# Seeding of the DMA completion semaphores for the stage stores, the x2d store and the expert output stores, with their wait counts

A Trainium2 kernel in raw Bass, reviewed for correctness before it was run.

## The reference

~~~python
import numpy as np
import jax
import jax.numpy as jnp
def _softmax(x, axis=-1):
    return jax.nn.softmax(x, axis=axis)
def _gelu(x):
    return jax.nn.gelu(x, approximate=True)
def _silu(x):
    return jax.nn.silu(x)
def _sigmoid(x):
    return jax.nn.sigmoid(x)
def _layernorm(x, axis=-1, eps=1e-05):
    m = jnp.mean(x, axis=axis, keepdims=True)
    v = jnp.var(x, axis=axis, keepdims=True)
    return (x - m) / jnp.sqrt(v + eps)
def _scatter_add(tgt, idx, src, axis=0):
    return tgt.at[idx].add(src)
def _segment_sum(src, seg, n):
    return jax.ops.segment_sum(src, seg, n)
kernel_name = 'mk_decoder_postln_d1_seqx_r4_0fdf3f'
def setup_inputs(seed: int=0):
    np.random.seed(seed)
    _w = jnp.asarray
    def _rec_inputs():
        import jax
        import jax.numpy as jnp
        _rk = jax.random.key(seed)
        x = -0.0002928 + 1 * jax.random.normal(jax.random.fold_in(_rk, 1), (8, 512, 256), jnp.float32)
        _lenS = 512 - jax.random.randint(jax.random.fold_in(_rk, 7), (8,), 0, max(1, 512 // 4) + 1, jnp.int32)
        _lenS2 = 1024 - jax.random.randint(jax.random.fold_in(_rk, 8), (8,), 0, max(1, 1024 // 4) + 1, jnp.int32)
        _ctx_512P = jax.random.normal(jax.random.fold_in(_rk, 11), (8, 16, 128), jnp.float32)
        _ctx_512c = jax.random.dirichlet(jax.random.fold_in(_rk, 511), 0.3 * jnp.ones((16,), jnp.float32), (8, 1024))
        _ctx_512t = jnp.einsum('bsk,bkd->bsd', _ctx_512c, _ctx_512P)
        _ctx_512t = _ctx_512t * jax.lax.rsqrt(jnp.mean(jnp.square(_ctx_512t)) + 1e-12) * 0.953939
        ctx_512 = 0.00222621 + 0.99962 * (_ctx_512t + 0.3 * jax.random.normal(jax.random.fold_in(_rk, 611), (8, 1024, 128), jnp.float32))
        return (x, ctx_512)
    x, ctx_512 = _rec_inputs()
    def _L0_attn_setup():
        import jax, jax.numpy as jnp
        import numpy as np
        import math
        B, N, DIM = (4, 1024, 256)
        HEADS, DHEAD, NRF = (16, 64, 64)
        STAB = 1e-06
        def _phi(t, RF):
            return jax.nn.relu(jnp.einsum('bhnd,hdr->bhnr', t, RF))
        key = jax.random.key(seed)
        k1, k2, k3, k4 = jax.random.split(key, 4)
        x = jax.random.normal(k1, (B, N, DIM), dtype=jnp.float32)
        W_qkv = jax.random.normal(k2, (DIM, 3 * HEADS * DHEAD), dtype=jnp.float32) * (1.0 / math.sqrt(DIM))
        RF = jax.random.normal(k3, (HEADS, DHEAD, NRF), dtype=jnp.float32) / math.sqrt(NRF)
        W_out = jax.random.normal(k4, (HEADS * DHEAD, DIM), dtype=jnp.float32) * (1.0 / math.sqrt(HEADS * DHEAD))
        b_out = jnp.zeros((DIM,), dtype=jnp.float32)
        return {'x': x, 'W_qkv': W_qkv, 'RF': RF, 'W_out': W_out, 'b_out': b_out}
    _L0_attn_all = _L0_attn_setup()
    _L0_attn_in = {k: v for k, v in _L0_attn_all.items() if k in ('W_qkv', 'RF', 'W_out', 'b_out')}
    del _L0_attn_all
    def _L0_xattn_setup():
        import jax, jax.numpy as jnp
        import numpy as np
        B, T, TC, C, CC, H = (2, 512, 128, 256, 128, 16)
        D = C // H
        def _heads(t):
            b, l, _ = t.shape
            return t.reshape(b, l, H, D).transpose(0, 2, 1, 3)
        key = jax.random.key(seed)
        ks = jax.random.split(key, 18)
        w = lambda k, i, o: jax.random.normal(k, (i, o), jnp.float32) / np.sqrt(i).astype(np.float32)
        return {'x': jax.random.normal(ks[0], (B, T, C), jnp.float32), 'cross_input': jax.random.normal(ks[1], (B, TC, CC), jnp.float32), 'Wk': w(ks[2], C, C), 'bk': jnp.zeros((C,), jnp.float32), 'Wq': w(ks[3], C, C), 'bq': jnp.zeros((C,), jnp.float32), 'Wv': w(ks[4], C, C), 'bv': jnp.zeros((C,), jnp.float32), 'Wck': w(ks[5], CC, C), 'bck': jnp.zeros((C,), jnp.float32), 'Wcq': w(ks[6], C, C), 'bcq': jnp.zeros((C,), jnp.float32), 'Wcv': w(ks[7], CC, C), 'bcv': jnp.zeros((C,), jnp.float32), 'Wp': w(ks[8], C, C), 'bp': jnp.zeros((C,), jnp.float32)}
    _L0_xattn_all = _L0_xattn_setup()
    _L0_xattn_in = {k: v for k, v in _L0_xattn_all.items() if k in ('Wk', 'bk', 'Wq', 'bq', 'Wv', 'bv', 'Wck', 'bck', 'Wcq', 'bcq', 'Wcv', 'bcv', 'Wp', 'bp')}
    del _L0_xattn_all
    def _L0_ffn_setup():
        import jax, jax.numpy as jnp
        import numpy as np
        B, S, D, H, E = (4, 512, 256, 1024, 8)
        key = jax.random.key(seed)
        ks = jax.random.split(key, 8)
        s_d = 1.0 / np.sqrt(D)
        s_h = 1.0 / np.sqrt(H)
        return {'x': jax.random.normal(ks[0], (B, S, D), dtype=jnp.float32), 'gate_w': jax.random.uniform(ks[1], (E, D), jnp.float32, -s_d, s_d), 'gate_b': jax.random.uniform(ks[2], (E,), jnp.float32, -s_d, s_d), 'w1': jax.random.uniform(ks[3], (E, H, D), jnp.float32, -s_d, s_d), 'b1': jax.random.uniform(ks[4], (E, H), jnp.float32, -s_d, s_d), 'w2': jax.random.uniform(ks[5], (E, D, H), jnp.float32, -s_h, s_h), 'b2': jax.random.uniform(ks[6], (E, D), jnp.float32, -s_h, s_h)}
    _L0_ffn_all = _L0_ffn_setup()
    _L0_ffn_in = {k: v for k, v in _L0_ffn_all.items() if k in ('gate_w', 'gate_b', 'w1', 'b1', 'w2', 'b2')}
    del _L0_ffn_all
    return {'x': x, 'ctx_512': ctx_512, 'L0_attn_W_qkv': _L0_attn_in['W_qkv'], 'L0_attn_RF': _L0_attn_in['RF'], 'L0_attn_W_out': _L0_attn_in['W_out'], 'L0_attn_b_out': _L0_attn_in['b_out'], 'L0_xattn_Wk': _L0_xattn_in['Wk'], 'L0_xattn_bk': _L0_xattn_in['bk'], 'L0_xattn_Wq': _L0_xattn_in['Wq'], 'L0_xattn_bq': _L0_xattn_in['bq'], 'L0_xattn_Wv': _L0_xattn_in['Wv'], 'L0_xattn_bv': _L0_xattn_in['bv'], 'L0_xattn_Wck': _L0_xattn_in['Wck'], 'L0_xattn_bck': _L0_xattn_in['bck'], 'L0_xattn_Wcq': _L0_xattn_in['Wcq'], 'L0_xattn_bcq': _L0_xattn_in['bcq'], 'L0_xattn_Wcv': _L0_xattn_in['Wcv'], 'L0_xattn_bcv': _L0_xattn_in['bcv'], 'L0_xattn_Wp': _L0_xattn_in['Wp'], 'L0_xattn_bp': _L0_xattn_in['bp'], 'L0_ffn_gate_w': _L0_ffn_in['gate_w'], 'L0_ffn_gate_b': _L0_ffn_in['gate_b'], 'L0_ffn_w1': _L0_ffn_in['w1'], 'L0_ffn_b1': _L0_ffn_in['b1'], 'L0_ffn_w2': _L0_ffn_in['w2'], 'L0_ffn_b2': _L0_ffn_in['b2']}
def reference(x, ctx_512, L0_attn_W_qkv, L0_attn_RF, L0_attn_W_out, L0_attn_b_out, L0_xattn_Wk, L0_xattn_bk, L0_xattn_Wq, L0_xattn_bq, L0_xattn_Wv, L0_xattn_bv, L0_xattn_Wck, L0_xattn_bck, L0_xattn_Wcq, L0_xattn_bcq, L0_xattn_Wcv, L0_xattn_bcv, L0_xattn_Wp, L0_xattn_bp, L0_ffn_gate_w, L0_ffn_gate_b, L0_ffn_w1, L0_ffn_b1, L0_ffn_w2, L0_ffn_b2):
    import jax
    import jax.numpy as jnp
    def _L0_attn_ref(x, W_qkv, RF, W_out, b_out):
        import jax, jax.numpy as jnp
        import numpy as np
        import math
        B, N, DIM = (4, 1024, 256)
        HEADS, DHEAD, NRF = (16, 64, 64)
        STAB = 1e-06
        def _phi(t, RF):
            return jax.nn.relu(jnp.einsum('bhnd,hdr->bhnr', t, RF))
        b, n, _ = x.shape
        qkv = x @ W_qkv
        q, k, v = jnp.split(qkv, 3, axis=-1)
        def to_heads(t):
            return t.reshape(b, n, HEADS, DHEAD).transpose(0, 2, 1, 3)
        q, k, v = (to_heads(q), to_heads(k), to_heads(v))
        phi_q = _phi(q, RF)
        phi_k = _phi(k, RF)
        kv = jnp.einsum('bhnr,bhnd->bhrd', phi_k, v)
        out = jnp.einsum('bhnr,bhrd->bhnd', phi_q, kv)
        k_sum = phi_k.sum(axis=2)
        normalizer = jnp.einsum('bhnr,bhr->bhn', phi_q, k_sum)[..., None] + STAB
        out = out / normalizer
        out = out.transpose(0, 2, 1, 3).reshape(b, n, HEADS * DHEAD)
        out = out @ W_out + b_out
        return out
    def _L0_xattn_ref(x, cross_input, Wk, bk, Wq, bq, Wv, bv, Wck, bck, Wcq, bcq, Wcv, bcv, Wp, bp):
        import jax, jax.numpy as jnp
        import numpy as np
        B, T, TC, C, CC, H = (2, 512, 128, 256, 128, 16)
        D = C // H
        def _heads(t):
            b, l, _ = t.shape
            return t.reshape(b, l, H, D).transpose(0, 2, 1, 3)
        scale = np.float32(1.0 / np.sqrt(D))
        q = _heads(x @ Wq + bq)
        k = _heads(x @ Wk + bk)
        v = _heads(x @ Wv + bv)
        att = jnp.einsum('bhqd,bhkd->bhqk', q, k) * scale
        causal = jnp.tril(jnp.ones((T, T), bool))
        att = jnp.where(causal[None, None], att, -jnp.inf)
        y = jnp.einsum('bhqk,bhkd->bhqd', jax.nn.softmax(att, axis=-1), v)
        qc = _heads(x @ Wcq + bcq)
        kc = _heads(cross_input @ Wck + bck)
        vc = _heads(cross_input @ Wcv + bcv)
        attc = jnp.einsum('bhqd,bhkd->bhqk', qc, kc) * scale
        y = y + jnp.einsum('bhqk,bhkd->bhqd', jax.nn.softmax(attc, axis=-1), vc)
        y = y.transpose(0, 2, 1, 3).reshape(x.shape[0], T, C)
        return y @ Wp + bp
    def _L0_ffn_ref(x, gate_w, gate_b, w1, b1, w2, b2):
        import jax, jax.numpy as jnp
        import numpy as np
        B, S, D, H, E = (4, 512, 256, 1024, 8)
        b, s, d = x.shape
        xf = x.reshape(-1, d)
        logits = xf @ gate_w.T + gate_b
        top1 = jnp.argmax(logits, axis=-1)
        out = jnp.zeros_like(xf)
        n_experts = w1.shape[0]
        for e in range(n_experts):
            h = jax.nn.relu(xf @ w1[e].T + b1[e])
            y = h @ w2[e].T + b2[e]
            out = out + jnp.where((top1 == e)[:, None], y, jnp.zeros((), y.dtype))
        return out.reshape(b, s, d)
    x = _layernorm(x + _L0_attn_ref(x, L0_attn_W_qkv, L0_attn_RF, L0_attn_W_out, L0_attn_b_out), axis=-1)
    x = _layernorm(x + _L0_xattn_ref(x, ctx_512, L0_xattn_Wk, L0_xattn_bk, L0_xattn_Wq, L0_xattn_bq, L0_xattn_Wv, L0_xattn_bv, L0_xattn_Wck, L0_xattn_bck, L0_xattn_Wcq, L0_xattn_bcq, L0_xattn_Wcv, L0_xattn_bcv, L0_xattn_Wp, L0_xattn_bp), axis=-1)
    x = _layernorm(x + _L0_ffn_ref(x, L0_ffn_gate_w, L0_ffn_gate_b, L0_ffn_w1, L0_ffn_b1, L0_ffn_w2, L0_ffn_b2), axis=-1)
    return x
_drawn_inputs = setup_inputs
def setup_inputs(seed=0):
    import zlib
    import numpy as np
    out = dict(_drawn_inputs(seed))
    spreads = {'L0_attn_b_out': (0.0, 0.1),
     'L0_xattn_bk': (0.0, 0.8),
     'L0_xattn_bq': (0.0, 0.1),
     'L0_xattn_bv': (0.0, 0.1),
     'L0_xattn_bck': (0.0, 0.8),
     'L0_xattn_bcq': (0.0, 0.1),
     'L0_xattn_bcv': (0.0, 0.1),
     'L0_xattn_bp': (0.0, 0.1)}
    factors = {'L0_ffn_b1': 4.01, 'L0_ffn_b2': 3.163}
    for name, (base, spread) in spreads.items():
        noise = np.random.default_rng([zlib.crc32(name.encode()), seed]).standard_normal(out[name].shape)
        drawn = base * np.exp(spread * noise) if base else spread * noise
        out[name] = jnp.asarray(drawn.astype(out[name].dtype))
    for name, factor in factors.items():
        out[name] = (out[name] * factor).astype(out[name].dtype)
    return out
~~~

## The kernel before

This version passed the check below.

Parts that the change does not touch are left out, as marked.

~~~python
import numpy as np
import concourse.bass as bass
from concourse import mybir
from contextlib import ExitStack
F32 = mybir.dt.float32
F32R = mybir.dt.float32r
BF16 = mybir.dt.bfloat16
I32 = mybir.dt.int32
U32 = mybir.dt.uint32
ALU = mybir.AluOpType
ACT = mybir.ActivationFunctionType
AX = mybir.AxisListType
P = 128
B, T, C = 8, 512, 256
NT = T // P
KC = C // P
LH, LD = 16, 64
LR = LH * LD
NPAIR = LH // 2
XH, XD = 16, 16
TC_, CC = 1024, 128
NTC = TC_ // P
E, HID = 8, 1024
NHC = HID // P
LN_EPS = 1e-5
STAB = 1e-6
SCALE = float(1.0 / np.sqrt(XD))
NEG = -1e30
KROW = 4 * XD
MROW = KROW
VW = XD + 1
JOBS = [("kf0", "D"), ("qf0", "A"), ("kf1", "D"), ("qf1", "A"), ("kf2", "D"), ("qf2", "A"), ("kf3", "D"),
# ... lines 33 to 37 left out
NJ = len(JOBS)
JN = {name: n for n, (name, _) in enumerate(JOBS)}
ACT_AT = {name: sum(w in "AB" for _, w in JOBS[:n + 1]) for n, (name, w) in enumerate(JOBS)}
DVE_AT = {name: sum(w in "DB" for _, w in JOBS[:n + 1]) for n, (name, w) in enumerate(JOBS)}
N_ACT, N_DVE = ACT_AT["gate"], DVE_AT["gate"]
STAGED = ["kc0", "kc1", "k", "q", "qc"]
STORES = {"kc0": 1, "kc1": 1, "k": 2, "q": 2, "qc": 2}
NSB = 3 + 2 * NT
SELF_MAX = [[(3, 0)], [(2, 0), (0, 384)], [(1, 0)]]
NE_ = 2 + NTC // 2
SELF_EXP = [[(0, 0), (1, 512), (3, 896)], [(2, 0)]]
S_PLAN = [3, 2, 2, 2, 2, 0]
HS = 4
HG = 4
# ... lines 52 to 71 left out
ORDER = heads_order()
RING = [e for e in ORDER if e[0] in ("bank", "maxima", "turn")]
RING_AT = {e: n for n, e in enumerate(RING)}
NRING, NRED = len(RING), sum(e[0] != "maxima" for e in RING)
RED_AT = {e: sum(f[0] != "maxima" for f in RING[:n + 1]) for n, e in enumerate(RING)}
WCOLS = 2 * 512
TILE = 256
TH = TILE // P
NTILE = -(-(B * T + E * (TILE - 1)) // TILE) // 2 * 2
MAXT = B * T // TILE
assert NTILE * TILE >= B * T + E * (TILE - 1) - (TILE - 1)
def decoder(nc, x, xT, ctxT, wqkT, wv_l, rf, w_out, b_out, wk, bk, wq, bq, wv, bv, wck, bck, wcq, bcq,
            wcv, bcv, wp, bp, gate_wT, gate_b, w1T, b1p, w2T, b2, ident_d, mask_qk, mask_kq, sel_d,
            tri_d, iota_d, out, nb=B):
    x2d = nc.dram_tensor("x2d", [B * T, C], F32, kind="Internal").ap()
    xs = nc.dram_tensor("xs", [NTILE, TILE, C], F32, kind="Internal").ap()
    ys = nc.dram_tensor("ys", [NTILE, TILE, C], F32, kind="Internal").ap()
    with nc.sbuf_tensor("onehot", [P, B * NT, E], F32) as onehot:
        attentions(nc, x, xT, ctxT, wqkT, wv_l, rf, w_out, b_out, wk, bk, wq, bq, wv, bv, wck, bck,
                   wcq, bcq, wcv, bcv, wp, bp, gate_wT, gate_b, ident_d, mask_qk, mask_kq, sel_d,
                   onehot, x2d.rearrange("(b t) c -> b t c", b=B), xs, nb)
        experts(nc, onehot, x2d, xs, ys, w1T, b1p, w2T, b2, ident_d, tri_d, iota_d, out)
def attentions(nc, x, xT, ctxT, wqkT, wv_l, rf, w_out, b_out, wk, bk, wq, bq, wv, bv, wck, bck,
               wcq, bcq, wcv, bcv, wp, bp, gate_wT, gate_b, ident_d, mask_qk, mask_kq, sel_d,
               onehot, x2d, xs, nb):
    scr_k = nc.dram_tensor("scr_k", [2, C, T + TC_], F32, kind="Internal").ap()
    scr_q = nc.dram_tensor("scr_q", [2, C, 2 * T], F32, kind="Internal").ap()
    ctx = ExitStack()
    with ctx:
        def sb(name, shape, dt=F32):
            return ctx.enter_context(nc.sbuf_tensor(name, shape, dt))
        def sem(name):
            return ctx.enter_context(nc.semaphore(name))
# ... lines 105 to 173 left out
        ps = [ctx.enter_context(nc.psum_tensor(f"ps{i}", [P, WCOLS], F32)) for i in range(4)]
# ... lines 175 to 185 left out
        s_ln = sem("s_ln")
        s_st = {n: sem(f"s_st_{n}") for n in STAGED}
        s_hl = [sem(f"s_hl{i}") for i in range(HS)]
        s_zero = sem("s_zero")
        s_sc = sem("s_sc")
        s_red = sem("s_red")
        s_max = sem("s_max")
        s_mrow = sem("s_mrow")
        s_st2 = sem("s_st2")
        s_exp = sem("s_exp")
        s_av = sem("s_av")
        s_keep = sem("s_keep")
        s_ys = sem("s_ys")
        s_pace = sem("s_pace")
        s_zx = sem("s_zx")
        s_x2 = sem("s_x2")
        def cur(b, per, k):
            return b * per + (per + k)
        block = ctx.enter_context(nc.Block())
        LOADS = 23
        xs_flat = xs.rearrange("t r c -> (t r c)").rearrange("(p n) -> p n", p=P)
        NZ = xs_flat.shape[1] // (NPAIR * P)
        @block.sync
        def _(sp):
            def const(dst, src):
                sp.dma_start(dst, src).then_inc(s_const, 16)
            const(wqkT_s, wqkT.rearrange("(j p) c -> p j c", p=P))
            const(ident[:], ident_d)
            const(cstage[:, 0:P], mask_qk)
            const(cstage[:, P:2 * P], mask_kq)
            const(wvl[:], wv_l.rearrange("(k p) r -> p k r", p=P))
            const(wo[:], w_out.rearrange("(j p) c -> p j c", p=P))
            for dst, src in ((wq_s, wq), (wk_s, wk), (wcq_s, wcq), (wv_s, wv), (wp_s, wp)):
                const(dst[:], src.rearrange("(k p) c -> p k c", p=P))
            const(wck_s[:], wck)
            const(wcv_s[:], wcv)
            const(gw_s[:], gate_wT.rearrange("(k p) e -> p k e", p=P))
            for n, src in enumerate((bk, bck, bq, bcq)):
                sp.dma_start(bias_c[:, n, :], src.rearrange("(k p) -> p k", p=P),
                             allow_slow_non_contiguous=True).then_inc(s_const, 16)
            for dst, src in ((bo_bc, b_out), (bp_bc, bp), (bv_bc, bv), (bcv_bc, bcv), (gb_bc, gate_b)):
                const(dst[:], src.rearrange("(a c) -> a c", a=1).broadcast_to([P, dst.shape[1]]))
            sp.dma_start(sel_f, sel_d).then_inc(s_sel, 16)
            sp.wait_ge(s_setup, 1)
            rf_v = rf.rearrange("(j a) d r -> a d j r", a=2)
            sp.dma_start(rfbd[0:LD, :, 0:LD], rf_v[0]).then_inc(s_rf, 16)
            sp.dma_start(rfbd[LD:P, :, LD:P], rf_v[1]).then_inc(s_rf, 16)
            def load_x(b):
                sp.dma_start(x_s[:], x[b].rearrange("(i p) c -> p i c", p=P)).then_inc(s_x, 16)
                sp.dma_start(xT_s[:], xT[b].rearrange("(k p) t -> p k t", p=P)).then_inc(s_x, 16)
                sp.dma_start(ctxT_s[:], ctxT[b]).then_inc(s_x, 16)
            load_x(0)
# ... lines 238 to 240 left out
            def store(name, stg, scr, cols, m0, nm, b):
                sp.wait_ge(s_dve, cur(b, N_DVE, DVE_AT[name]))
                w = (cols.stop - cols.start)
                for m in range(nm):
                    src = stage[:, stg, :, m * w:(m + 1) * w]
                    dst = scr[:, (m0 + m) * P:(m0 + m + 1) * P, cols].rearrange("w r t -> r w t")
                    sp.dma_start(dst, src).then_inc(s_st[name], 16)
            def load_head(b, h):
                i = h % HS
                sp.wait_ge(s_zero, cur(b, XH, h - HS + 1))
                sp.sem_inc(s_pace, 1)
                sp.wait_ge(s_st2, cur(b, XH * NE_, (h - HS + 1) * NE_))
                sp.sem_inc(s_pace, 1)
                for w in range(2):
                    sp.dma_start(hk[i][32 * w:32 * w + 32, :].bitcast(F32),
                                 scr_k[:, h * XD:(h + 1) * XD, :]).then_inc(s_hl[i], 16)
                    for d in range(2):
                        sp.dma_start(hq[i][32 * w + 16 * d:32 * w + 16 * d + 16, :].bitcast(F32),
                                     scr_q[w, h * XD:(h + 1) * XD, :]).then_inc(s_hl[i], 16)
            with sp.Fori(0, nb) as b:
                store("kc0", 0, scr_k, slice(T, T + TC_), 0, 1, b)
                store("kc1", 1, scr_k, slice(T, T + TC_), 1, 1, b)
                store("k", 0, scr_k, slice(0, T), 0, 2, b)
                store("q", 1, scr_q, slice(0, T), 0, 2, b)
                store("qc", 0, scr_q, slice(T, 2 * T), 0, 2, b)
                following = sp.snap((b + 1) % nb)
                for n in STAGED:
                    sp.wait_ge(s_st[n], (b + 1) * (16 * STORES[n]))
                    sp.sem_inc(s_pace, 1)
                for h in range(XH):
                    load_head(b, h)
                    if h == 3:
                        sp.wait_ge(s_xb, cur(b, 2, 1))
                        sp.sem_inc(s_pace, 1)
                        sp.wait_ge(s_tile, cur(b, NJ, JN["v"] + 1))
                        sp.sem_inc(s_pace, 1)
                        load_x(following)
                sp.wait_ge(s_ln, cur(b, 2, 2))
                sp.sem_inc(s_pace, 1)
                sp.dma_start(x2d[b].rearrange("(i p) c -> p i c", p=P), x1[:]).then_inc(s_x2, 16)
            sp.wait_ge(s_x2, nb * 16)
            sp.wait_ge(s_x, (nb + 1) * 48)
        @block.gpsimd
        def _(pool):
            pool.sem_inc(s_xb, 2)
            pool.sem_inc(s_zero, XH)
            pool.wait_ge(s_const, 16 * LOADS)
            pool.wait_ge(s_setup, 2)
            with pool.Fori(0, nb) as b:
                pool.wait_ge(s_x, (b + 1) * 48)
                pool.wait_ge(s_dve, cur(b, N_DVE, DVE_AT["proj"] - N_DVE))
                for i in range(NT):
                    last = nc.gpsimd.tensor_tensor(xb[:, i, :], x_s[:, i, :], bo_bc[:], ALU.add)
                last.then_inc(s_xb, 1)
                pool.wait_ge(s_ln, cur(b, 2, 1))
                for i in range(NT):
                    last = nc.gpsimd.tensor_tensor(xb[:, i, :], x1[:, i, :], bp_bc[:], ALU.add)
                last.then_inc(s_xb, 1)
                pool.wait_ge(s_xb, cur(b, 2, 2))
                for h in range(XH):
                    pool.wait_ge(s_st2, cur(b, XH * NE_, (h + 1) * NE_))
                    z = zero1[MROW:MROW + 1, :].broadcast_to([1, 2 * T])
                    nc.gpsimd.tensor_tensor(hq[h % HS][MROW:MROW + 1, :], z, z, ALU.add).then_inc(s_zero, 1)
                    pool.wait_ge(s_zero, cur(b, XH, h + 1))
        @block.tensor
        def _(pe):
            mm, tr = nc.tensor.matmul, nc.tensor.transpose
            pe.sem_inc(s_tile, NJ)
            pe.sem_inc(s_sc, NRING)
            pe.sem_inc(s_st2, XH * NE_)
            pe.sem_inc(s_av, XH * NE_)
            pe.wait_ge(s_const, 16 * LOADS)
            pe.wait_ge(s_rf, 32)
# ... lines 314 to 319 left out
            def job(b, name, fill, act=None, dve=None):
                n = JN[name]
                prev = n - 4 if n >= 4 else max(m for m in range(NJ) if m % 4 == n % 4)
                back = n < 4
                former, who = JOBS[prev]
                a = [ACT_AT[former] - back * N_ACT] if who == "A" else []
                d = [DVE_AT[former] - back * N_DVE] if who != "A" else []
                a += [ACT_AT[act]] if act else []
                d += [DVE_AT[dve]] if dve else []
# ... lines 329 to 399 left out
            def turn_results(b, g, w):
# ... lines 401 to 404 left out
                last.then_inc(s_sc, 1)
            with pe.Fori(0, nb) as b:
                pe.wait_ge(s_x, (b + 1) * 48)
                pe.wait_ge(s_setup, 2)
# ... lines 409 to 536 left out
                for kind, h, n in ORDER:
# ... lines 538 to 545 left out
                    elif kind == "turn":
                        turn_results(b, h, n)
                pe.wait_ge(s_ys, cur(b, XH // HG, XH // HG))
                job(b, "yT", turn(y_s))
                job(b, "proj", rows(yT_s, wp_s), act="yT")
# ... lines 551 to 560 left out
        def _(act):
            act.sem_inc(s_act, N_ACT)
            act.sem_inc(s_mrow, XH)
            act.sem_inc(s_exp, XH * NE_)
            act.sem_inc(s_keep, XH // HG)
            with act.Fori(0, nb) as b:
                def full(name):
                    act.wait_ge(s_tile, cur(b, NJ, JN[name] + 1))
                    return ps[JN[name] % 4]
                def relu_q(i):
                    t = full(f"qf{i}")
                    nc.scalar.activation(phiq[:, 2 * i:2 * i + 2, :], t[:].rearrange("p (a t) -> p a t", a=2),
                                         ACT.Relu).then_inc(s_act, 1)
                for i in range(NT):
                    relu_q(i)
                t = full("g0")
                nc.scalar.activation(g_s[:, 0, :], t[:], ACT.Copy).then_inc(s_act, 1)
                t = full("kv")
                act.wait_ge(s_setup, 2)
                act.wait_ge(s_zx, 16 * NZ)
                tv = t[:].rearrange("p (j r) -> p j r", j=NPAIR)
                nc.scalar.activation(kvbd[0:LD, :, 0:LD], tv[0:LD, :, 0:LD], ACT.Copy)
                nc.scalar.activation(kvbd[LD:P, :, LD:P], tv[LD:P, :, LD:P], ACT.Copy).then_inc(s_act, 1)
                for k in range(2):
                    t = full(f"m{k}")
                    nc.scalar.activation(m_s[:, 4 * k:4 * k + 4, :], t[:].rearrange("p (a c) -> p a c", a=4),
                                         ACT.Copy).then_inc(s_act, 1)
                t = full("rT")
                nc.scalar.activation(rT[:], t[0:2 * LH, 0:T], ACT.Copy).then_inc(s_act, 1)
                def high_part(name, stg, bias_n, whole_m=None):
                    t = full(name)
                    used = {"kc0": "qc", "kc1": "q", "k": "kc0", "q": "kc1", "qc": "k"}[name]
                    back = 1 if name in ("kc0", "kc1") else 0
                    act.wait_ge(s_st[used], (b + 1 - back) * (16 * STORES[used]))
                    if whole_m is not None:
                        last = nc.scalar.activation(stage[:, stg, 0, :].bitcast(F32R), t[:], ACT.Identity,
                                                    bias=bias_c[:, bias_n, whole_m:whole_m + 1])
                    else:
                        for m in range(2):
                            last = nc.scalar.activation(stage[:, stg, 0, m * T:(m + 1) * T].bitcast(F32R),
                                                        t[:, m * T:(m + 1) * T], ACT.Identity,
                                                        bias=bias_c[:, bias_n, m:m + 1])
                    last.then_inc(s_act, 1)
                high_part("kc0", 0, 1, 0)
                high_part("kc1", 1, 1, 1)
                t = full("x1T")
                nc.scalar.activation(x1T[:], t[:].rearrange("p (c t) -> p c t", c=KC), ACT.Copy).then_inc(s_act, 1)
                high_part("k", 0, 0)
                high_part("q", 1, 2)
                high_part("qc", 0, 3)
                def maxima(h):
                    n = RING_AT["maxima", h, 0]
                    act.wait_ge(s_sc, cur(b, NRING, n + 1))
                    pb = ps[2][:, (n % 2) * 512:(n % 2) * 512 + 512]
                    nc.scalar.activation(hq[h % HS][MROW:MROW + 1, 0:T], pb[64:65, :], ACT.Copy)
                    nc.scalar.activation(hq[h % HS][MROW:MROW + 1, T:2 * T], pb[96:97, :],
                                         ACT.Copy).then_inc(s_mrow, 1)
                def exp_step(h, n):
                    g = h * NE_ + n
# ... lines 620 to 646 left out
        def _(dve):
            v = nc.vector
            steps = [0]
            NSTEP = 52
            dve.sem_inc(s_dve, N_DVE)
            dve.sem_inc(s_ln, 2)
            dve.sem_inc(s_red, NRED)
            dve.sem_inc(s_max, XH)
            dve.sem_inc(s_ys, XH // HG)
            for t in (rfbd, kvbd[:]):
                v.memset(t, 0.0)
# ... lines 658 to 668 left out
                v.memset(hq[i][MROW:P, :].bitcast(F32), 0.0)
            v.memset(ykeep[:], 0.0).then_inc(s_setup, 1)
            dve.wait_ge(s_setup, 1)
            for i in range(HS):
                v.memset(hk[i][MROW:MROW + 1, :].bitcast(F32), -1.0)
            dve.wait_ge(s_const, 16 * LOADS)
            v.tensor_copy(identb[:], ident[:])
            v.tensor_copy(mqk[:], cstage[:, 0:P])
            v.tensor_copy(mkq[:], cstage[:, P:2 * P])
            dve.wait_ge(s_sel, 16)
            v.tensor_copy(sel[:], sel_f)
            for n, w in enumerate((wqf, wkf)):
                for c in range(KC):
                    dve.wait_ge(s_wprod, 2 * n + c + 1)
                    last = v.tensor_copy(w[:, c, :], ps[2 * n + c][:])
            last.then_inc(s_setup, 1)
            with dve.Fori(0, nb) as b:
                def step(ins):
                    steps[0] += 1
                    ins.then_inc(s_dstep, 1)
                    dve.wait_ge(s_dstep, b * NSTEP + steps[0])
                def full(name):
                    dve.wait_ge(s_tile, cur(b, NJ, JN[name] + 1))
                    return ps[JN[name] % 4]
                for n in ("q", "qc"):
                    dve.wait_ge(s_st[n], b * (16 * STORES[n]))
                for i in range(NT):
                    t = full(f"kf{i}")
                    v.tensor_scalar(phik[:, i, :], t[:], 0.0, None, ALU.max).then_inc(s_dve, 1)
                t = full("g1")
                v.tensor_copy(g_s[:, 1, :], t[:]).then_inc(s_dve, 1)
                t = full("ksum")
                W = LH + 2
                v.tensor_copy(ksbd[0:LD, 0:7 * W + 1:W], t[0:LD, 0:NPAIR])
                v.tensor_copy(ksbd[LD:P, 1:7 * W + 2:W], t[LD:P, 0:NPAIR]).then_inc(s_dve, 1)
                t = full("norm")
                step(v.tensor_scalar(den[:], t[:, 0:NT * LH].rearrange("p (i h) -> p i h", i=NT), STAB, None, ALU.add))
                step(v.reciprocal(rden[:], den[:]))
                step(v.tensor_copy(rhl[:, :, 0:LH], rden[:]))
                v.tensor_tensor(rhl[:, :, LH:2 * LH], rden[:], rhl[:, :, 0:LH].bitcast(F32),
                                ALU.subtract).then_inc(s_dve, 1)
                for k in range(4):
                    t = full(f"bc{k}")
                    v.tensor_tensor(phiq[:, 2 * k:2 * k + 2, :], phiq[:, 2 * k:2 * k + 2, :],
                                    t[:].rearrange("p (a t) -> p a t", a=2), ALU.mult).then_inc(s_dve, 1)
                def layer_norm():
                    layer_norm_steps(v, step, r_s, x1, stats, mv, nwt, nwi, s_ln)
                t = full("attn")
                dve.wait_ge(s_xb, cur(b, 2, 1))
                v.tensor_tensor(r_s[:], t[:].rearrange("p (i c) -> p i c", i=NT), xb[:], ALU.add).then_inc(s_dve, 1)
                dve.wait_ge(s_dve, cur(b, N_DVE, DVE_AT["attn"]))
                dve.wait_ge(s_x2, b * 16)
                layer_norm()
                for k in range(2):
                    t = full(f"vc{k}")
                    for a in range(4):
                        last = v.tensor_tensor(vca[:, 4 * k + a, :, 0:XD],
                                               t[:, a * C:(a + 1) * C].rearrange("p (h d) -> p h d", h=XH),
                                               bcv_bc[:].rearrange("p (h d) -> p h d", h=XH), ALU.add)
                    last.then_inc(s_dve, 1)
                def low_part(name, stg, bias_n, whole_m=None):
                    t = full(name)
                    dve.wait_ge(s_act, cur(b, N_ACT, ACT_AT[name]))
                    for m in range(2):
                        bm = m if whole_m is None else whole_m
                        last = v.scalar_tensor_tensor(stage[:, stg, 1, m * 512:(m + 1) * 512].bitcast(F32R),
                                                      t[:, m * 512:(m + 1) * 512], bias_c[:, bias_n, bm:bm + 1],
                                                      stage[:, stg, 0, m * 512:(m + 1) * 512], ALU.add, ALU.subtract)
                    last.then_inc(s_dve, 1)
                low_part("kc0", 0, 1, 0)
                low_part("kc1", 1, 1, 1)
                low_part("k", 0, 0)
                low_part("q", 1, 2)
                low_part("qc", 0, 3)
                t = full("v")
                for i in range(NT):
                    last = v.tensor_tensor(va[:, i, :, 0:XD],
# ... lines 746 to 764 left out
                def results(g, w):
# ... lines 766 to 771 left out
                    if w == 1:
                        dve.wait_ge(s_red, cur(b, NRED, RED_AT["turn", g, w]))
                        v.tensor_tensor(y_s[:, :, g * HG * XD:(g + 1) * HG * XD].rearrange("p i (h d) -> p i h d", h=HG),
                                        yn[:, 0], yn[:, 1], ALU.add).then_inc(s_ys, 1)
                        dve.wait_ge(s_ys, cur(b, XH // HG, g + 1))
                for kind, h, n in RING:
                    if kind == "bank":
# ... lines 779 to 821 left out
def experts(nc, onehot, x2d, xs, ys, w1T, b1p, w2T, b2, ident_d, tri_d, iota_d, out):
    ctx = ExitStack()
    with ctx:
        def sb(name, shape, dt=F32):
            return ctx.enter_context(nc.sbuf_tensor(name, shape, dt))
        def sem(name):
            return ctx.enter_context(nc.semaphore(name))
# ... lines 829 to 839 left out
        st = [sb(f"st{i}", [P, E]) for i in range(2)]
        eidf = sb("eidf", [P, NTILE])
        eidc = sb("eidc", [P, NTILE, E])
        eid = sb("eid", [P, NTILE], I32)
        slotf = sb("slotf", [P, B * NT])
        slot = sb("slot", [P, B * NT], U32)
# ... lines 846 to 859 left out
        pr = ctx.enter_context(nc.psum_tensor("pr", [P, 2, 512], F32))
        px = ctx.enter_context(nc.psum_tensor("px", [P, 512], F32))
        ph = [ctx.enter_context(nc.psum_tensor(f"ph{i}", [P, 512], F32)) for i in range(2)]
        py = [ctx.enter_context(nc.psum_tensor(f"py{i}", [P, 512], F32)) for i in range(2)]
        s_c = sem("e_const")
        s_pace = sem("e_pace")
        s_x2 = sem("e_x2")
        s_one = sem("e_ones")
        s_cnt = sem("e_cnt")
# ... lines 869 to 877 left out
        s_yo = sem("e_yo")
        s_ys = [sem(f"e_ys{i}") for i in range(2)]
        s_g = [sem(f"e_g{i}") for i in range(2)]
        s_r = sem("e_r")
# ... lines 882 to 886 left out
        def _(sp):
            for dst, src in ((ident, ident_d), (tri, tri_d), (iota, iota_d)):
                sp.dma_start(dst[:], src).then_inc(s_c, 16)
            sp.dma_start(x2s[:], x2d.rearrange("(n p) c -> p n c", p=P)).then_inc(s_x2, 16)
            sp.wait_ge(s_route, 2)
            with sp.Fori(0, NTILE // 2) as tt:
                for i in range(2):
                    t = tt * 2 + i
                    e = sp.value_load(eid[0:1, bass.ds(t, 1)], min_val=0, max_val=E - 1)
                    sp.wait_ge(s_yo, tt * 2 + (i + 1))
                    sp.sem_inc(s_pace, 1)
                    sp.dma_start(w1s[i][:], w1T[bass.ds(e, 1)].rearrange("a (k p) h -> p (a k) h", p=P)).then_inc(s_w[i], 16)
                    sp.dma_start(w2s[i][:], w2T[bass.ds(e, 1)].rearrange("a (k p) c -> p (a k) c", p=P)).then_inc(s_w[i], 16)
                    sp.dma_start(b1s[i][:], b1p[bass.ds(e, 1)].rearrange("a p k -> (a p) k")).then_inc(s_w[i], 16)
                    sp.dma_start(b2s[i][:], b2[bass.ds(e, 1)].broadcast_to([P, C])).then_inc(s_w[i], 16)
                    if i == 0:
                        sp.wait_ge(s_xs, 16 * B * NT)
                    sp.dma_start(xin[i][:], xs[bass.ds(t, 1)].rearrange("a (n p) c -> p (a n) c", p=P)).then_inc(s_w[i], 16)
            for n in range(B):
                i = n % 2
                sp.wait_ge(s_ln, n + 1)
                sp.dma_start(out[n].rearrange("(i p) c -> p i c", p=P), res[i][:]).then_inc(s_out[i], 16)
            for i in range(2):
                sp.wait_ge(s_out[i], 16 * B // 2)
        @block.gpsimd
        def _(pool):
            pool.wait_ge(s_x2, 16)
            pool.wait_ge(s_route, 1)
            xs_rows = xs.rearrange("t r c -> (t r) c")
            ys_rows = ys.rearrange("t r c -> (t r) c")
            for j in range(B * NT):
                nc.gpsimd.indirect_dma_start(
                    xs_rows, bass.IndirectOffsetOnAxis(slot[:, j:j + 1], 0), x2s[:, j, :], None,
                    bounds_check=NTILE * TILE - 1).then_inc(s_xs, 16)
            for i in range(2):
                pool.wait_ge(s_ys[i], 16 * NTILE // 2)
            for n in range(B):
                if n >= 2:
                    pool.wait_ge(s_r, n - 1)
                for a in range(NT):
                    j = n * NT + a
                    nc.gpsimd.indirect_dma_start(
                        rows[n % 2][:, a, :], None, ys_rows, bass.IndirectOffsetOnAxis(slot[:, j:j + 1], 0),
                        bounds_check=NTILE * TILE - 1).then_inc(s_g[n % 2], 16)
        @block.tensor
        def _(pe):
            mm, tr = nc.tensor.matmul, nc.tensor.transpose
            oh = onehot[:].rearrange("p n e -> p (n e)")
            pe.wait_ge(s_c, 48)
            pe.wait_ge(s_one, 1)
            mm(pr[:, 0, 0:B * NT * E], tri[:], oh, start=True, stop=True)
            mm(pr[:, 1, 0:B * NT * E], ones[:], oh, start=True, stop=True).then_inc(s_cnt, 1)
            pe.sem_inc(s_xt, 2)
            pe.sem_inc(s_h, 2 * NH2)
            pe.sem_inc(s_y, 2)
            with pe.Fori(0, NTILE // 2) as tt:
                for i in range(2):
                    pe.wait_ge(s_w[i], (tt + 1) * 80)
                    pe.wait_ge(s_xc, tt * 2 + (i + 1))
                    for k in range(KC):
                        for n in range(TH):
                            last = tr(px[:, k * TILE + n * P:k * TILE + (n + 1) * P], xin[i][:, n, k * P:(k + 1) * P], ident[:])
                    last.then_inc(s_xt, 1)
                    pe.wait_ge(s_xc, tt * 2 + (i + 2))
                    for c in range(NH2):
                        g = i * NH2 + c
                        pe.wait_ge(s_ha, tt * (2 * NH2) + (2 * NH2 + g - 1))
                        for a in range(2):
                            for k in range(KC):
                                last = mm(ph[g % 2][:, a * TILE:(a + 1) * TILE],
                                          w1s[i][:, k, (2 * c + a) * P:(2 * c + a + 1) * P], xinT[i][:, k, :],
                                          start=k == 0, stop=k == KC - 1)
                        last.then_inc(s_h, 1)
                    pe.wait_ge(s_ha, tt * (2 * NH2) + (2 * NH2 + (i + 1) * NH2))
                    pe.wait_ge(s_yo, tt * 2 + (i + 1))
                    for n in range(TH):
                        for c in range(NHC):
                            last = mm(py[i][:, n * C:(n + 1) * C], hT[i][:, c, n * P:(n + 1) * P], w2s[i][:, c, :],
                                      start=c == 0, stop=c == NHC - 1)
                    last.then_inc(s_y, 1)
        @block.scalar
        def _(act):
            act.sem_inc(s_xc, 1)
            act.sem_inc(s_ha, 2 * NH2)
            with act.Fori(0, NTILE // 2) as tt:
                for i in range(2):
                    act.wait_ge(s_xt, tt * 2 + (2 + i + 1))
                    nc.scalar.activation(xinT[i][:], px[:].rearrange("p (k t) -> p k t", k=KC), ACT.Copy).then_inc(s_xc, 1)
                    act.wait_ge(s_y, tt * 2 + (i + 1))
                    for c in range(NH2):
                        g = i * NH2 + c
                        act.wait_ge(s_h, tt * (2 * NH2) + (2 * NH2 + g + 1))
                        for a in range(2):
                            last = nc.scalar.activation(hT[i][:, 2 * c + a, :], ph[g % 2][:, a * TILE:(a + 1) * TILE],
                                                        ACT.Relu, bias=b1s[i][:, 2 * c + a:2 * c + a + 1])
                        last.then_inc(s_ha, 1)
                    act.wait_ge(s_yo, tt * 2 + (2 + i + 1))
                    act.dma_start(ys[bass.ds(tt * 2 + i, 1)].rearrange("a (n p) c -> p (a n) c", p=P),
                                  yo[i][:]).then_inc(s_ys[i], 16)
        @block.vector
        def _(dve):
            v = nc.vector
            steps = [0]
            def step(ins):
                steps[0] += 1
                ins.then_inc(s_step, 1)
                dve.wait_ge(s_step, steps[0])
            v.memset(ones[:], 1.0).then_inc(s_one, 1)
            dve.wait_ge(s_c, 48)
            step(v.tensor_scalar(mt[:], iota[:, 0:MAXT], float(TILE), None, ALU.mult))
            dve.wait_ge(s_cnt, 1)
            J = B * NT
# ... lines 999 to 1009 left out
            step(v.reduce_sum(tiles[:], big[:], AX.X))
            step(v.memset(st[0][:, 0:1], 0.0))
            step(v.tensor_copy(st[0][:, 1:E], tiles[:, 0:E - 1]))
            src, k, n = st[0], 1, 1
            while k < E:
                dst = st[n % 2]
                v.tensor_copy(dst[:, 0:k], src[:, 0:k])
                step(v.tensor_tensor(dst[:, k:E], src[:, k:E], src[:, 0:E - k], ALU.add))
                src, k, n = dst, 2 * k, n + 1
            first, firstrow = src, st[n % 2]
            step(v.tensor_scalar(firstrow[:], first[:], float(TILE), None, ALU.mult))
            step(v.tensor_tensor(other[:], total[:], cnt[:], ALU.subtract))
            step(v.tensor_tensor(other[:], other[:], within[:], ALU.add))
            step(v.tensor_tensor(other[:], other[:], firstrow[:].unsqueeze(1).broadcast_to([P, J, E]), ALU.add))
            step(v.tensor_tensor(other[:], other[:], onehot[:], ALU.mult))
            step(v.reduce_sum(slotf[:], other[:], AX.X))
            v.tensor_copy(slot[:], slotf[:]).then_inc(s_route, 1)
            step(v.tensor_tensor(eidc[:], iota[:, 0:NTILE].unsqueeze(2).broadcast_to([P, NTILE, E]),
                                 first[:].unsqueeze(1).broadcast_to([P, NTILE, E]), ALU.is_ge))
            step(v.reduce_sum(eidf[:], eidc[:], AX.X))
            v.tensor_scalar(eid[:], eidf[:], 1.0, None, ALU.subtract).then_inc(s_route, 1)
            dve.sem_inc(s_yo, 2)
            with dve.Fori(0, NTILE // 2) as tt:
                for i in range(2):
                    dve.wait_ge(s_y, tt * 2 + (2 + i + 1))
                    dve.wait_ge(s_ys[i], tt * 16)
                    v.tensor_tensor(yo[i][:], py[i][:].rearrange("p (n c) -> p n c", n=TH),
                                    b2s[i][:].unsqueeze(1).broadcast_to([P, TH, C]), ALU.add).then_inc(s_yo, 1)
            for n in range(B):
                i = n % 2
                dve.wait_ge(s_g[i], (n // 2 + 1) * NT * 16)
                if n >= 2:
                    dve.wait_ge(s_out[i], (n // 2) * 16)
                v.tensor_tensor(res[i][:], rows[i][:], x2s[:, n * NT:(n + 1) * NT, :], ALU.add).then_inc(s_r, 1)
                dve.wait_ge(s_r, n + 1)
                layer_norm_steps(v, step, res[i], res[i], stats, mv, nwt, nwi, s_ln)
                dve.wait_ge(s_ln, n + 1)
_ORDER = ("x xT ctxT wqkT wv_l rf w_out b_out wk bk wq bq wv bv wck bck wcq bcq wcv bcv wp bp "
          "gate_wT gate_b w1T b1p w2T b2 ident mask_qk mask_kq sel tri iota").split()
def kernel(**inputs):
    from concourse import bacc as _bacc
    from concourse.bass_utils import run_bass_kernel_spmd as _run
    d = {k: np.asarray(v) for k, v in inputs.items()}
    c = np.ascontiguousarray
    w_qkv = d["L0_attn_W_qkv"]
    a = {
        "x": d["x"], "xT": c(d["x"].transpose(0, 2, 1)), "ctxT": c(d["ctx_512"].transpose(0, 2, 1)),
        "wqkT": c(w_qkv[:, :2 * LR].T), "wv_l": c(w_qkv[:, 2 * LR:]), "rf": d["L0_attn_RF"],
        "w_out": d["L0_attn_W_out"], "b_out": d["L0_attn_b_out"],
        "gate_wT": c(d["L0_ffn_gate_w"].T), "gate_b": d["L0_ffn_gate_b"],
        "w1T": c(d["L0_ffn_w1"].transpose(0, 2, 1)),
# ... lines 1061 to 1077 left out
    for name in _ORDER:
        arrays[f"in_{name}"] = c(a[name])
        args.append(nc.dram_tensor(f"in_{name}", a[name].shape, mybir.dt.from_np(a[name].dtype), kind="ExternalInput").ap())
    args.append(nc.dram_tensor("out_0", (B, T, C), F32, kind="ExternalOutput").ap())
# ... lines 1082 to 1085 left out
~~~

## The change

The compute semaphores that this kernel waits for through `cur(b, per, k)` start one loop period ahead, so `cur(b, per, k)` is never zero or negative on the first trip. This change gives the same form to the DMA semaphores `s_st[n]`, the attention part's `s_x2` and the experts' `s_ys[i]`. The engine that issues the DMAs adds one trip's worth of increments before its loop, and every wait on these semaphores rises by that amount. The order of loads, compute and stores is meant to stay as it was.

~~~diff
--- before.py
+++ after.py
@@ -208,8 +208,11 @@
         @block.sync
         def _(sp):
             def const(dst, src):
                 sp.dma_start(dst, src).then_inc(s_const, 16)
+            sp.sem_inc(s_x2, 16)
+            for n in STAGED:
+                sp.sem_inc(s_st[n], 16 * STORES[n])
             const(wqkT_s, wqkT.rearrange("(j p) c -> p j c", p=P))
             const(ident[:], ident_d)
             const(cstage[:, 0:P], mask_qk)
             const(cstage[:, P:2 * P], mask_kq)
@@ -264,9 +267,9 @@
                 store("q", 1, scr_q, slice(0, T), 0, 2, b)
                 store("qc", 0, scr_q, slice(T, 2 * T), 0, 2, b)
                 following = sp.snap((b + 1) % nb)
                 for n in STAGED:
-                    sp.wait_ge(s_st[n], (b + 1) * (16 * STORES[n]))
+                    sp.wait_ge(s_st[n], cur(b, 16 * STORES[n], 16 * STORES[n]))
                     sp.sem_inc(s_pace, 1)
                 for h in range(XH):
                     load_head(b, h)
                     if h == 3:
@@ -277,9 +280,9 @@
                         load_x(following)
                 sp.wait_ge(s_ln, cur(b, 2, 2))
                 sp.sem_inc(s_pace, 1)
                 sp.dma_start(x2d[b].rearrange("(i p) c -> p i c", p=P), x1[:]).then_inc(s_x2, 16)
-            sp.wait_ge(s_x2, nb * 16)
+            sp.wait_ge(s_x2, (nb + 1) * 16)
             sp.wait_ge(s_x, (nb + 1) * 48)
         @block.gpsimd
         def _(pool):
             pool.sem_inc(s_xb, 2)
@@ -590,9 +593,9 @@
                 def high_part(name, stg, bias_n, whole_m=None):
                     t = full(name)
                     used = {"kc0": "qc", "kc1": "q", "k": "kc0", "q": "kc1", "qc": "k"}[name]
                     back = 1 if name in ("kc0", "kc1") else 0
-                    act.wait_ge(s_st[used], (b + 1 - back) * (16 * STORES[used]))
+                    act.wait_ge(s_st[used], cur(b, 16 * STORES[used], (1 - back) * 16 * STORES[used]))
                     if whole_m is not None:
                         last = nc.scalar.activation(stage[:, stg, 0, :].bitcast(F32R), t[:], ACT.Identity,
                                                     bias=bias_c[:, bias_n, whole_m:whole_m + 1])
                     else:
@@ -690,9 +693,9 @@
                 def full(name):
                     dve.wait_ge(s_tile, cur(b, NJ, JN[name] + 1))
                     return ps[JN[name] % 4]
                 for n in ("q", "qc"):
-                    dve.wait_ge(s_st[n], b * (16 * STORES[n]))
+                    dve.wait_ge(s_st[n], cur(b, 16 * STORES[n], 0))
                 for i in range(NT):
                     t = full(f"kf{i}")
                     v.tensor_scalar(phik[:, i, :], t[:], 0.0, None, ALU.max).then_inc(s_dve, 1)
                 t = full("g1")
@@ -716,9 +719,9 @@
                 t = full("attn")
                 dve.wait_ge(s_xb, cur(b, 2, 1))
                 v.tensor_tensor(r_s[:], t[:].rearrange("p (i c) -> p i c", i=NT), xb[:], ALU.add).then_inc(s_dve, 1)
                 dve.wait_ge(s_dve, cur(b, N_DVE, DVE_AT["attn"]))
-                dve.wait_ge(s_x2, b * 16)
+                dve.wait_ge(s_x2, cur(b, 16, 0))
                 layer_norm()
                 for k in range(2):
                     t = full(f"vc{k}")
                     for a in range(4):
@@ -918,9 +921,9 @@
                 nc.gpsimd.indirect_dma_start(
                     xs_rows, bass.IndirectOffsetOnAxis(slot[:, j:j + 1], 0), x2s[:, j, :], None,
                     bounds_check=NTILE * TILE - 1).then_inc(s_xs, 16)
             for i in range(2):
-                pool.wait_ge(s_ys[i], 16 * NTILE // 2)
+                pool.wait_ge(s_ys[i], 16 * NTILE // 2 + 16)
             for n in range(B):
                 if n >= 2:
                     pool.wait_ge(s_r, n - 1)
                 for a in range(NT):
@@ -967,8 +970,10 @@
         @block.scalar
         def _(act):
             act.sem_inc(s_xc, 1)
             act.sem_inc(s_ha, 2 * NH2)
+            for i in range(2):
+                act.sem_inc(s_ys[i], 16)
             with act.Fori(0, NTILE // 2) as tt:
                 for i in range(2):
                     act.wait_ge(s_xt, tt * 2 + (2 + i + 1))
                     nc.scalar.activation(xinT[i][:], px[:].rearrange("p (k t) -> p k t", k=KC), ACT.Copy).then_inc(s_xc, 1)
@@ -1031,9 +1036,9 @@
             dve.sem_inc(s_yo, 2)
             with dve.Fori(0, NTILE // 2) as tt:
                 for i in range(2):
                     dve.wait_ge(s_y, tt * 2 + (2 + i + 1))
-                    dve.wait_ge(s_ys[i], tt * 16)
+                    dve.wait_ge(s_ys[i], tt * 16 + 16)
                     v.tensor_tensor(yo[i][:], py[i][:].rearrange("p (n c) -> p n c", n=TH),
                                     b2s[i][:].unsqueeze(1).broadcast_to([P, TH, C]), ALU.add).then_inc(s_yo, 1)
             for n in range(B):
                 i = n % 2
~~~

## The check

The check is the build for the chip, then a run in the instruction-level simulator with its race detector on. The run must end, and the outputs must be finite and agree with the reference within bounds. The ways it can end:

A. it passes
B. a data race: two accesses to the same memory (SBUF, PSUM or DRAM) that nothing orders, a PSUM bank conflict among them
C. a semaphore race: a wait that different increments can meet, or an increment or clear that is not ordered with a wait and can change what the wait sees
D. deadlock or hang: instructions wait on each other for ever, whether the build finds the cycle, the simulator stops, or the run times out
E. NaN or inf turns up in an output or on the way
F. wrong values: finite, but they differ from the reference by more than the check allows
G. a read of memory that was never written or still holds another tile's data, or an access out of bounds
H. the build refuses the kernel: no space, an operand or instruction that the hardware rules do not allow, or a check of the builder such as low-precision accumulation
I. the chip stops the program with an error

## The review, before the run

The change touches only semaphore arithmetic. No buffer, shape, dtype or engine instruction on data changes. The risks are an offset that does not match its seed, an increment that a first-trip wait can confuse with the seed, and a rule against seeding a semaphore that DMAs increment.

**`s_st[n]`.** Let S = `16 * STORES[n]`, which is 16 for `kc0` and `kc1` and 32 for `k`, `q` and `qc`. The seed is S, and each trip adds S through `store`.
- SP's wait `cur(b, S, S)` is (b+2)S. After trip b's stores the total is S + (b+1)S, the same number.
- `high_part` with `back=0` waits for (b+2)S, which means this trip's store of `used` has landed.
- `high_part` with `back=1` waits for (b+1)S, which means the previous trip's store. On trip 0 the seed alone meets it.
- DVE's `cur(b, S, 0)` is (b+1)S, which is the old `b * S` plus the seed.
- `(1 - back) * 16 * STORES[used]` groups correctly and gives 0 or S.

**`s_x2` in attentions.** The seed is 16 and each trip adds 16. DVE waits for (b+1)·16 before `layer_norm()` rewrites `x1`, so trip b−1's store has finished reading. SP's last wait is `(nb + 1) * 16`, or 144 for nb = 8, equal to 16 + 8·16. The experts' `s_x2` is a different semaphore, `e_x2`, and its wait for 16 rightly stays.

**`s_ys[i]` in experts.** ACT seeds 16 and adds 16 per `tt`. DVE's `tt * 16 + 16` admits the rewrite of `yo[i]` only after the store of trip tt−1. Pool's `16 * NTILE // 2 + 16` is 8·NTILE + 16, the exact total. The attention part's `s_ys` is a separate compute semaphore and is untouched.

**Can another increment meet a wait early?** Each seed runs on the engine that later issues the DMAs, so program order puts it before any DMA increment.
- Trip b's `q` store is issued after `sp.wait_ge(s_dve, ... DVE_AT["q"])`, which lies after DVE's wait at the top of the trip.
- Trip b's `qc` store needs DVE's `low_part("qc")`. That follows ACT's `high_part("qc")`, and so follows ACT's earlier `kc0` wait on `s_st["qc"]`.
- The `x1` store follows `s_ln`, which DVE raises after its `s_x2` wait.
- The `ys` store follows `s_yo`, which DVE raises after its `s_ys[i]` wait.

No later DMA can therefore fill an earlier threshold. Two stores sharing one semaphore are waited for only at the full total, so partial counts from the DMA engines cannot pass a wait.

**Deadlock.** SP's seeds stand before its first DMA and before any SP wait. ACT's seeds stand before its `Fori`. First-trip waits that used to be for zero now depend only on these unconditional instructions.

**Build.** `sem_inc` amounts of 16 and 32 are smaller than `pe.sem_inc(s_st2, XH * NE_)`, which is 96 and was already accepted. `cur` already feeds `wait_ge` on every engine concerned. On SP, `sem_inc` directly before `dma_start` already occurs with `s_pace`.

**Least trusted place.** It is `sp.sem_inc(s_x2, 16)` and the other seeds on semaphores that DMAs increment. The Trainium skill's "DMA: Bandwidth & Descriptors" page advises dedicating a semaphore to DMA and having it at 0 at its first DMA use. Before the change no seeded semaphore was visibly a DMA semaphore. If the builder or the race detector enforces that advice, this is what it would reject. The seeds are whole multiples of 16, they are ordered before the first DMA, and only totals are waited for, so the arithmetic itself gives no cause. A wait left unshifted in the omitted lines would also be weakened, but every visible use of the three groups is shifted.

**Values, NaN, PSUM.** Data paths, banks and initialisation are as in the passing version.

Chances: A 77%, B 3%, C 9%, D 3%, E 1%, F 1%, G 1%, H 4%, I 1%.

Forecast: A

## The result

The version passed the check.

## Which parts matter

Each of these was run through the same check:

- the change without its part at lines 268 to 281 (from `sp.wait_ge(s_st[n], (b + 1) * (16 * STORES[n]))`) of the kernel before: failed with a data race ("RaceCondition: Single-core race (core 0) / READ(scr_q) without proper synchronization with prior op WRITE(scr_q) that updates s_st_q to 48, but this READ only waited on s_st_q >= 32. Both are SDMA packets (numbered per (queue, engine) ring, over the whole run, in the order their producers registered them): prior is packets on HWDGE queue of SP (qSPDynamicHW) engines 0,1,2,3,4,5,6,7,8,9,10,11,12,13,14,15 (#45 on engine 0); current is packets on HWDGE queue of SP (qSPDynamicHW) engines 0,1,2,3,4,5,6,7,8,9,10,11,12,13,14,15 (#50 on engine 0): the two DMAs s")
- the change without its part at lines 694 to 720 (from `dve.wait_ge(s_st[n], b * (16 * STORES[n]))`) of the kernel before: failed with a data race ("RaceCondition: Single-core race (core 0) / WRITE(x1) without proper synchronization with prior op READ(x1) that updates s_x2 to 32, but this WRITE only waited on s_x2 >= 0. The prior op is SDMA packets on HWDGE queue of SP (qSPDynamicHW) engines 0,1,2,3,4,5,6,7,8,9,10,11,12,13,14,15 (#148 on engine 0). / Prior Instruction I-405 :  SP DMACopy out=[dt.float32@x2d_set:R[SP_tmp_403][[256, 128], [32768, 4], [1, 256]], R64[SP_bcreg1_lo:SP_bcreg1_hi]] in=[dt.float32@x1_set:[[1024, 128], [256, 4], [1, 256]], R64[SP_bcreg1_lo:SP_bcreg1_hi]] queue=qSPDynamicHW mod")
- the change without its part at lines 971 to 1035 (from `with act.Fori(0, NTILE // 2) as tt:`) of the kernel before: deadlocked ("DeadlockException: Deadlock detected! / simulate(): machine quiescent with 17 timeline(s) still parked — deadlock: /   core 0 I-5045: parked on SemWait { wait: SyncWait { sync_type: semaphore, id: 155, ant_name: Some("e_ln"), wait_mode: sem_ge_imm, wait_value: Some(1), wait_reg: None }, receive_overhead_ns: 0 }")

## Why

Each seed is one trip's worth of increments, and every visible wait on that semaphore rose by the same amount. Each wait therefore still asks for the same stores as before. The three runs with a part left out show what happens when the two sides disagree.

**SP's wait before the head loads.** For `q`, one trip adds 32, so `sp.sem_inc(s_st[n], 16 * STORES[n])` starts the count at 32. Trip 0's two stores bring it to 48 and then 64, and `cur(b, 16 * STORES[n], 16 * STORES[n])` asks for 64.

With the part at lines 268 to 281 left out, the wait on trip 0 stays at 32 and the seed alone meets it. The tool reported just that: a read of `scr_q` against a write that takes `s_st_q` "to 48", while the read "only waited on s_st_q >= 32".

The code suggests why `scr_q` was named. ACT's `high_part` for `k`, `q` and `qc` waits for the stores of `kc0`, `kc1` and `k`, and SP's later stores follow those through `s_dve`. Only the `q` and `qc` stores depend on SP's wait alone. That part also held the last `s_x2` wait, whose slip alone was not run.

**The rewrite of `x1`.** The `x2d` store reads `x1`, and DVE's next trip writes it again in `layer_norm()`. The seed is 16, so trip 0's store lifts `s_x2` to 32. `cur(b, 16, 0)` asks for 32 on trip 1.

With the part at lines 694 to 720 left out, the wait on trip 1 is `b * 16`, or 16, which the seed already gives. The run failed with a write of `x1` against the read that "updates s_x2 to 32". The message prints `s_x2 >= 0`, where the count for trip 1 gives 16. Nothing shown explains that figure. The same part held DVE's `q` and `qc` waits. Whether they alone would fail was not run, and ACT's `high_part` for `kc0` and `kc1` waits on the same stores.

**The expert output stores.** `NTILE` is 24: 4096 + 2040 rows over 256, rounded up. ACT's seed of 16 plus 12 stores of 16 gives 208, exactly Pool's `16 * NTILE // 2 + 16`.

The part at lines 971 to 1035 held ACT's seed and DVE's offset, but not Pool's. Without it, `s_ys[i]` stops at 192 and Pool still asks for 208. In Pool's code this wait stands before the gathers that raise `s_g`. In DVE's code `s_g` is waited for before `layer_norm_steps`, which raises `s_ln`. In SP's code `sp.wait_ge(s_ln, n + 1)` stands after the loop and before the `out` stores. So SP waits for DVE, DVE for Pool, and Pool for increments that never come. The tool names SP's wait on `e_ln` for 1; the two steps behind it are read from the code.

**Early fills.** SP waits for the full total of every staged semaphore in each trip before the next trip's stores. No later store can fill an earlier trip's threshold there. The `x1` and `ys` stores follow DVE's own waits through `s_ln` and `s_yo`.

The seeds stand ahead of the first DMA on the engine that issues it. Leaving out SP's seeds alone, `high_part`'s offset alone or Pool's offset alone was not run. By count, without SP's seeds DVE's trip-0 waits for `q` and `qc` would ask for 32 before any of those stores is issued, a hang before SP reaches its own waits.

## On a chip

The Trainium skill's page "DMA: Bandwidth & Descriptors" says a semaphore used by DMA must be 0 at its first DMA use, and these start at 16 or 32. The build and the simulator accepted that. No chip run is shown, so whether the chip does is open.

## The review in hindsight

The forecast of a pass was right. The deciding step was to set each wait beside its seed and its per-trip total: "(b+2)S. After trip b's stores the total is S + (b+1)S, the same number", and likewise 144 for `s_x2` and "8·NTILE + 16, the exact total" for `s_ys[i]`. Two of the runs show seeds without their offsets, and one shows an offset without its seed. Those are the mismatches this comparison would catch.

Keeping `e_x2` apart from the attention part's `s_x2`, and the two semaphores called `s_ys` apart, also mattered. An offset on the wrong one would have changed a correct wait.

One step was thin. "No later DMA can therefore fill an earlier threshold" was drawn after working through `q`, `qc`, `x1` and `ys`, but not `kc0`, `kc1` or `k`. The line that closes all five is SP's own wait for the full total in every trip. The conclusion stands. Naming the seeded DMA semaphores as the least trusted place was reasonable, and the check did not reject them.

## What to carry to other kernels

When a change seeds a semaphore, list every wait on it across all engines and compare each with seed plus per-trip total, on the first and second trips and at the end. A seed without the matching offset can let a wait pass a trip early, which in two of the runs here showed as a data race; an offset without the seed leaves the count one period short of the wait, which in the third showed as a deadlock. In a deadlock, follow the reported wait back through the engines, since it may be several steps from the wrong number. Check semaphores of the same name in different functions separately. For a semaphore that DMAs increment, the page's line under On a chip speaks against seeding it; the build and the simulator accepted it here, and whether the chip does is open.
